# Padding-buffer initialisation and its hand-off to the load queue in the setup of a raw two-layer GNN kernel (GAT, then relational GCN, each with residual and layernorm)

A Trainium2 kernel in raw Bass, reviewed for correctness before it was run.

## The reference

~~~python
import numpy as np
import jax
import jax.numpy as jnp
def _softmax(x, axis=-1):
    return jax.nn.softmax(x, axis=axis)
def _gelu(x):
    return jax.nn.gelu(x, approximate=True)
def _silu(x):
    return jax.nn.silu(x)
def _sigmoid(x):
    return jax.nn.sigmoid(x)
def _layernorm(x, axis=-1, eps=1e-05):
    m = jnp.mean(x, axis=axis, keepdims=True)
    v = jnp.var(x, axis=axis, keepdims=True)
    return (x - m) / jnp.sqrt(v + eps)
def _scatter_add(tgt, idx, src, axis=0):
    return tgt.at[idx].add(src)
def _segment_sum(src, seg, n):
    return jax.ops.segment_sum(src, seg, n)
kernel_name = 'mk_gnn_resnorm_d2_gnn_r32_c1112f'
def setup_inputs(seed: int=0):
    np.random.seed(seed)
    _w = jnp.asarray
    def _rec_inputs():
        import jax
        import jax.numpy as jnp
        _gk = jax.random.key(seed)
        x = -0.0003713 + 1 * jax.random.normal(jax.random.fold_in(_gk, 1), (3125, 128), jnp.float32)
        src = jax.random.randint(jax.random.fold_in(_gk, 2), (100000,), 0, 3125, jnp.int32)
        dst = jax.random.randint(jax.random.fold_in(_gk, 3), (100000,), 0, 3125, jnp.int32)
        _o = jnp.argsort(dst, stable=True)
        src = src[_o]
        dst = dst[_o]
        edge_type_8 = jax.random.randint(jax.random.fold_in(_gk, 13), (100000,), 0, 8, jnp.int32)
        return (x, src, dst, edge_type_8)
    x, src, dst, edge_type_8 = _rec_inputs()
    def _L0_gnn_setup():
        import jax, jax.numpy as jnp
        import numpy as np
        NEG_SLOPE = 0.2
        EPS = 1e-16
        N_NODES = 3125
        N_EDGES = 50000
        D = 128
        H = 4
        C = 32
        L = 3
        def _gat_layer(h, src, dst, Ws, Wd, a_s, a_d, bias):
            N = h.shape[0]
            xs = (h @ Ws).reshape(N, H, C)
            xd = (h @ Wd).reshape(N, H, C)
            alpha_s = jnp.sum(xs * a_s, axis=-1)
            alpha_d = jnp.sum(xd * a_d, axis=-1)
            e = alpha_s[src] + alpha_d[dst]
            e = jax.nn.leaky_relu(e, NEG_SLOPE)
            emax = jax.ops.segment_max(e, dst, num_segments=N)
            ex = jnp.exp(e - emax[dst])
            denom = jax.ops.segment_sum(ex, dst, num_segments=N)
            alpha = ex / (denom[dst] + EPS)
            msg = xs[src] * alpha[:, :, None]
            out = jax.ops.segment_sum(msg, dst, num_segments=N)
            return out.reshape(N, H * C) + bias
        key = jax.random.key(seed)
        ks = jax.random.split(key, 7)
        x = jax.random.normal(ks[0], (N_NODES, D), dtype=jnp.float32)
        edge_index = jax.random.randint(ks[1], (2, N_EDGES), 0, N_NODES, dtype=jnp.int32)
        scale = 1.0 / np.sqrt(D)
        Ws = jax.random.normal(ks[2], (L, D, H * C), dtype=jnp.float32) * scale
        Wd = jax.random.normal(ks[3], (L, D, H * C), dtype=jnp.float32) * scale
        att_s = jax.random.normal(ks[4], (L, H, C), dtype=jnp.float32) * scale
        att_d = jax.random.normal(ks[5], (L, H, C), dtype=jnp.float32) * scale
        b = jnp.zeros((L, H * C), dtype=jnp.float32)
        return {'x': x, 'edge_index': edge_index, 'Ws': Ws, 'Wd': Wd, 'att_s': att_s, 'att_d': att_d, 'b': b}
    _L0_gnn_all = _L0_gnn_setup()
    _L0_gnn_in = {k: v for k, v in _L0_gnn_all.items() if k in ('Ws', 'Wd', 'att_s', 'att_d', 'b')}
    del _L0_gnn_all
    def _L1_gnn_setup():
        import jax, jax.numpy as jnp
        import numpy as np
        N_NODES = 50000
        N_EDGES = 18750
        IN_FEAT = 128
        OUT_FEAT = 128
        NUM_RELS = 8
        key = jax.random.key(seed)
        ks = jax.random.split(key, 9)
        return {'h': jax.random.normal(ks[0], (N_NODES, IN_FEAT), dtype=jnp.float32), 'W': jax.random.normal(ks[1], (NUM_RELS, IN_FEAT, OUT_FEAT), dtype=jnp.float32) * 0.05, 'bias_term': jax.random.normal(ks[2], (NUM_RELS, OUT_FEAT), dtype=jnp.float32) * 0.05, 'gate_weight': jax.random.normal(ks[3], (NUM_RELS, OUT_FEAT, 1), dtype=jnp.float32) * 0.05, 'gate_bias': jax.random.normal(ks[4], (NUM_RELS, 1), dtype=jnp.float32) * 0.05, 'loop_weight': jax.random.normal(ks[5], (IN_FEAT, OUT_FEAT), dtype=jnp.float32) * 0.05, 'src': jax.random.randint(ks[6], (N_EDGES,), 0, N_NODES, dtype=jnp.int32), 'dst': jax.random.randint(ks[7], (N_EDGES,), 0, N_NODES, dtype=jnp.int32), 'rel': jax.random.randint(ks[8], (N_EDGES,), 0, NUM_RELS, dtype=jnp.int32)}
    _L1_gnn_all = _L1_gnn_setup()
    _L1_gnn_in = {k: v for k, v in _L1_gnn_all.items() if k in ('W', 'bias_term', 'gate_weight', 'gate_bias', 'loop_weight')}
    del _L1_gnn_all
    return {'x': x, 'src': src, 'dst': dst, 'edge_type_8': edge_type_8, 'L0_gnn_Ws': _L0_gnn_in['Ws'], 'L0_gnn_Wd': _L0_gnn_in['Wd'], 'L0_gnn_att_s': _L0_gnn_in['att_s'], 'L0_gnn_att_d': _L0_gnn_in['att_d'], 'L0_gnn_b': _L0_gnn_in['b'], 'L1_gnn_W': _L1_gnn_in['W'], 'L1_gnn_bias_term': _L1_gnn_in['bias_term'], 'L1_gnn_gate_weight': _L1_gnn_in['gate_weight'], 'L1_gnn_gate_bias': _L1_gnn_in['gate_bias'], 'L1_gnn_loop_weight': _L1_gnn_in['loop_weight']}
def reference(x, src, dst, edge_type_8, L0_gnn_Ws, L0_gnn_Wd, L0_gnn_att_s, L0_gnn_att_d, L0_gnn_b, L1_gnn_W, L1_gnn_bias_term, L1_gnn_gate_weight, L1_gnn_gate_bias, L1_gnn_loop_weight):
    import jax
    import jax.numpy as jnp
    def _L0_gnn_ref(x, edge_index, Ws, Wd, att_s, att_d, b):
        import jax, jax.numpy as jnp
        import numpy as np
        NEG_SLOPE = 0.2
        EPS = 1e-16
        N_NODES = 3125
        N_EDGES = 50000
        D = 128
        H = 4
        C = 32
        L = 3
        def _gat_layer(h, src, dst, Ws, Wd, a_s, a_d, bias):
            N = h.shape[0]
            xs = (h @ Ws).reshape(N, H, C)
            xd = (h @ Wd).reshape(N, H, C)
            alpha_s = jnp.sum(xs * a_s, axis=-1)
            alpha_d = jnp.sum(xd * a_d, axis=-1)
            e = alpha_s[src] + alpha_d[dst]
            e = jax.nn.leaky_relu(e, NEG_SLOPE)
            emax = jax.ops.segment_max(e, dst, num_segments=N)
            ex = jnp.exp(e - emax[dst])
            denom = jax.ops.segment_sum(ex, dst, num_segments=N)
            alpha = ex / (denom[dst] + EPS)
            msg = xs[src] * alpha[:, :, None]
            out = jax.ops.segment_sum(msg, dst, num_segments=N)
            return out.reshape(N, H * C) + bias
        src = edge_index[0]
        dst = edge_index[1]
        h = x
        for i in range(L):
            h = _gat_layer(h, src, dst, Ws[i], Wd[i], att_s[i], att_d[i], b[i])
            if i < L - 1:
                h = jax.nn.relu(h)
        return h
    def _L1_gnn_ref(h, W, bias_term, gate_weight, gate_bias, loop_weight, src, dst, rel):
        import jax, jax.numpy as jnp
        import numpy as np
        N_NODES = 50000
        N_EDGES = 18750
        IN_FEAT = 128
        OUT_FEAT = 128
        NUM_RELS = 8
        n_nodes = h.shape[0]
        loop_message = h @ loop_weight
        xw = jnp.einsum('ni,rio->rno', h, W)
        msg = xw[rel, src] + bias_term[rel]
        gw = gate_weight[..., 0]
        gate = jax.nn.sigmoid(jnp.sum(msg * gw[rel], axis=-1) + gate_bias[rel, 0])
        agg = jax.ops.segment_sum(msg * gate[:, None], dst, num_segments=n_nodes)
        node_repr = agg + loop_message
        return jax.nn.relu(node_repr)
    edge_index = jnp.stack([src, dst])
    x = _layernorm(x + _L0_gnn_ref(x, edge_index, L0_gnn_Ws, L0_gnn_Wd, L0_gnn_att_s, L0_gnn_att_d, L0_gnn_b), axis=-1)
    x = _layernorm(x + _L1_gnn_ref(x, L1_gnn_W, L1_gnn_bias_term, L1_gnn_gate_weight, L1_gnn_gate_bias, L1_gnn_loop_weight, src, dst, edge_type_8), axis=-1)
    return x
_drawn_inputs = setup_inputs
def setup_inputs(seed=0):
    import zlib
    import numpy as np
    out = dict(_drawn_inputs(seed))
    spreads = {'L0_gnn_b': (0.0, 0.1)}
    factors = {}
    for name, (base, spread) in spreads.items():
        noise = np.random.default_rng([zlib.crc32(name.encode()), seed]).standard_normal(out[name].shape)
        drawn = base * np.exp(spread * noise) if base else spread * noise
        out[name] = jnp.asarray(drawn.astype(out[name].dtype))
    for name, factor in factors.items():
        out[name] = (out[name] * factor).astype(out[name].dtype)
    return out
~~~

## The kernel before

This version failed with a data race:

~~~text
RaceCondition: Single-core race (core 0)
WRITE(x_nm) without proper synchronization with prior op WRITE(x_nm) which is DVE instruction #4, but this WRITE is only synchronized with DVE instructions through #3. The current op is SDMA packets on HWDGE queue of SP (qSPDynamicHW) engines 0 (#10 on engine 0).
Prior Instruction I-3488 : DVE Memset out=[dt.float32@x_nm_set+3072:[[3200, 128], [1, 128]]] mode=Const constant=0 
Current Instruction I-63 :  SP DMACopy out=[dt.float32@x_nm_set+3072:[[3200, 53], [1, 128]]] in=[dt.float32@in_x_dram_set+393216:[[128, 53], [1, 128]]] queue=qSPDynamicHW mode=Copy oob_is_err=True cce_op=AluOpType.bypass single_packet=False ant_dge_precooked=True  update:S[s_xin]+=16
~~~

~~~python
from contextlib import ExitStack
import concourse.bass as bass
from concourse import mybir
F32 = mybir.dt.float32
I32 = mybir.dt.int32
ALU = mybir.AluOpType
ACT = mybir.ActivationFunctionType
AX = mybir.AxisListType.X
ENG = mybir.EngineType
P = 128
N = 3125
E = 100000
D = 128
H = 4
C = D // H
L = 3
NREL = 8
SLOPE = 0.2
EPS_DEN = 1e-16
EPS_LN = 1e-5
W = P // H
J = 4
GE = J * P
GR = 98
G = 2 * GR
NT = (N + P - 1) // P
NP = NT * P
NW = NP // W
PAD_DST = (N + W - 1) // W * W - 1
RING = 14
ITS = G // RING
HALF = RING // 2
LAG_FREE = 10
RW = D + 1 + H
AW = D + 1
BIG = 1e30
FLOOR = 1e15
VB = 512
VMAX = G * (N // W + 1) + 2 * VB
FULL = 2
assert RING * ITS == G and PAD_DST < NP
def filled(t):
    return t + 1 + FULL
def freed(t):
    return t + 1
def build(nc, x, src, dst, et, Ws, Wd, att_s, att_d, gat_b, Wr, rel_b, gate_w, gate_b, loop_w, out):
    with ExitStack() as ctx:
        def sb(name, shape, dt=F32):
            return ctx.enter_context(nc.sbuf_tensor(name, shape, dt))
        def sem(name):
            return ctx.enter_context(nc.semaphore(name))
        xtab = nc.dram_tensor("xtab", (NP, RW), F32).ap()
        gtab = nc.dram_tensor("gtab", (NP * NREL, D), F32).ap()
        vis = nc.dram_tensor("vis", (VMAX,), I32).ap()
        ident = sb("ident", [P, P])
        eye_w = sb("eye_w", [P, W])
        node_no = sb("node_no", [P, NP])
        x_nm = sb("x_nm", [P, NT, D])
        h_fm = sb("h_fm", [P, NP])
        acc = sb("acc", [P, NW * AW])
        ring = sb("ring", [P, RING, J, RW])
        stage = sb("stage", [P, NT, RW])
        dst_e = sb("dst_e", [P, G, J])
        idx_gat = sb("idx_gat", [P, G * J], I32)
        idx_rel = sb("idx_rel", [P, G * J], I32)
        idx_now = sb("idx_now", [P, 2, HALF * J], I32)
        w_gat = sb("w_gat", [P, L, D + H])
        w_now = sb("w_now", [P, D + H])
        wd_sb = sb("wd_sb", [P, L, D])
        ad_w = sb("ad_w", [P, L, H])
        adx_now = sb("adx_now", [P, H, W])
        bias_gat = sb("bias_gat", [P, L])
        relu_floor = sb("relu_floor", [P, L])
        att_bc = sb("att_bc", [P, 2, L, D])
        ad4 = sb("ad4", [P, NW])
        nmax = sb("nmax", [P, NW])
        rden = sb("rden", [P, NW])
        dist = sb("dist", [P, 2, J, W])
        lmask = sb("lmask", [P, 2, J, P])
        ad_col = sb("ad_col", [P, 2])
        relu4 = sb("relu4", [P, GE])
        zt = sb("zt", [P, 2, GE])
        zmax = sb("zmax", [P, 1])
        nmax_new = sb("nmax_new", [P, 2])
        drop = sb("drop", [P, 2])
        pt = sb("pt", [P, 2, GE])
        fade = sb("fade", [P, 2])
        pe_w = sb("pe_w", [P, 2, J, P])
        wr_sb = sb("wr_sb", [P, NREL, D])
        relb_bc = sb("relb_bc", [P, NREL * D])
        gw_bc = sb("gw_bc", [P, NREL * D])
        gateb_bc = sb("gateb_bc", [P, NREL])
        wg = sb("wg", [P, NREL])
        gbias = sb("gbias", [P, NREL])
        gz = sb("gz", [P, 2, NREL])
        ge = sb("ge", [P, 2, NREL])
        gate = sb("gate", [P, 2, NREL])
        loop_sb = sb("loop_sb", [P, D])
        bn6 = sb("bn6", [P, NT, 6])
        mv = sb("mv", [P, NT, 2])
        rstd = sb("rstd", [P, NT])
        vcode = sb("vcode", [P, J], I32)
        vnum = sb("vnum", [P, J])
        ctl_f = sb("ctl_f", [1, 1])
        ctl = sb("ctl", [1, 4], I32)
        incl_i = sb("incl_i", [1, G], I32)
        acc_w = acc[:].rearrange("p (w c) -> p w c", c=AW)
        ring_flat = ring[:].rearrange("p r j c -> p (r j c)")
        diag = ring_flat[:, 0:NP]
        diag_t = ring_flat[:, NP:2 * NP]
        msg = ring_flat[:, 0:2 * NREL * D].rearrange("p (b m) -> p b m", b=2)
        gmsg = ring_flat[:, 2 * NREL * D:4 * NREL * D].rearrange("p (b m) -> p b m", b=2)
        rows_i = [acc[0:GR, k * 1024:(k + 1) * 1024].bitcast(I32).rearrange("p (r e) -> p r e", r=2)
                  for k in range(3)]
        rows_f = [acc[0:GR, (3 + k) * 1024:(4 + k) * 1024].rearrange("p (r e) -> p r e", r=2)
                  for k in range(3)]
        mm = acc[0:GR, 6144:6148]
        mmi = acc[0:GR, 6148:6152].bitcast(I32)
        lo_cnt = acc[0:GR, 6152:6156]
        lo_cnt_x = acc[0:GR, 6156:6156 + 4 * P].rearrange("p (k m) -> p k m", k=4)
        vrow = acc[:, 6700:6700 + 6 * G].rearrange("p (k g) -> p k g", k=6)
        ones_g, incl, off, gap, step_k, lead = (vrow[:, k, :] for k in range(6))
        vge = acc[:, 8000:8000 + J * G].rearrange("p (q g) -> p q g", q=J)
        vwt = acc[:, 8800:8800 + J * G].rearrange("p (q g) -> p q g", q=J)
        fold = acc[:, 9600:9600 + NREL * D]
        vsum = acc[:, 10700:10700 + J]
        ps = [ctx.enter_context(nc.psum_tensor(f"bank{i}", [P, 512], F32)) for i in range(8)]
        ps_scores, ps_w, ps_sum, ps_x = ps[0:2], ps[2:4], ps[4:6], ps[6:8]
        s_const = sem("s_const")
        s_w = sem("s_w")
        s_xin = sem("s_xin")
        s_edge = sem("s_edge")
        s_pad = sem("s_pad")
        s_rows = sem("s_rows")
        s_set = sem("s_set")
        s_setf = sem("s_setf")
        s_lc = sem("s_lc")
        s_ctl = sem("s_ctl")
        s_code = sem("s_code")
        s_vis = sem("s_vis")
        s_ready = sem("s_ready")
        s_now = sem("s_now")
        s_h = sem("s_h")
        s_t = sem("s_t")
        s_tu = sem("s_tu")
        s_ad = sem("s_ad")
        s_adu = sem("s_adu")
        s_tab = sem("s_tab")
        s_zero = sem("s_zero")
        s_idx = sem("s_idx")
        s_row = [sem(f"s_row{k}") for k in range(RING)]
        s_landed = sem("s_landed")
        s_free = sem("s_free")
        s_mask = sem("s_mask")
        s_sc = sem("s_sc")
        s_relu = sem("s_relu")
        s_max = sem("s_max")
        s_p = sem("s_p")
        s_pt = sem("s_pt")
        s_pc = sem("s_pc")
        s_sum = sem("s_sum")
        s_acc = sem("s_acc")
        s_n = sem("s_n")
        s_nu = sem("s_nu")
        s_var = sem("s_var")
        s_root = sem("s_root")
        s_norm = sem("s_norm")
        s_x1 = sem("s_x1")
        s_x1u = sem("s_x1u")
        s_m = sem("s_m")
        s_mu = sem("s_mu")
        s_gz = sem("s_gz")
        s_ge = sem("s_ge")
        s_gate = sem("s_gate")
        s_gm = sem("s_gm")
        s_gt = [sem(f"s_gt{b}") for b in range(2)]
        s_stood = sem("s_stood")
        s_out = sem("s_out")
        block = ctx.enter_context(nc.Block())
        edge_lists = (dst, src, et)
        full_rows = E // GE - GR
        tail = E - (GR + full_rows) * GE
        def stand(eng, s, value):
            eng.wait_ge(s, value)
            eng.sem_inc(s_stood, 1)
        def counts(eng):
            eng.wait_ge(s_ctl, 1)
            n_pairs = eng.value_load(ctl[0:1, 0:1], min_val=G // 2, max_val=VMAX // 2)
            n_visits = eng.value_load(ctl[0:1, 1:2], min_val=G, max_val=VMAX)
            tail = eng.value_load(ctl[0:1, 3:4], min_val=G - 4, max_val=VMAX - 4)
            return n_pairs, n_visits, tail
        def codes(eng, kind, first, n):
            _, got = nc.values_load_multi_w_load_instructions(
                vis[bass.ds(first, n)].rearrange("(a b) -> a b", a=1), engines=[kind], min_val=0,
                max_val=(RING << 15) - 1, skip_runtime_bounds_check_because="made on chip from slot, group and window")
            return got
        MADE = "the codes are made on chip from slot, group and window numbers"
        def slot_of(eng, code):
            return nc.s_assert_within(code >> 15, 0, RING - 1, skip_runtime_bounds_check_because=MADE)
        def group_of(eng, code):
            return nc.s_assert_within((code >> 7) & 255, 0, G - 1, skip_runtime_bounds_check_because=MADE)
        def window_of(eng, code):
            return nc.s_assert_within(code & 127, 0, NW - 1, skip_runtime_bounds_check_because=MADE)
        @block.sync
        def _(sp):
            for k, a in enumerate(edge_lists):
                sp.dma_start(rows_i[k][:, 0, :], a[0:GR * GE].rearrange("(p e) -> p e", e=GE)).then_inc(s_edge, 16)
            sp.wait_ge(s_pad, 1)
            for k, a in enumerate(edge_lists):
                sp.dma_start(rows_i[k][0:full_rows, 1, :],
                             a[GR * GE:(GR + full_rows) * GE].rearrange("(p e) -> p e", e=GE)).then_inc(s_edge, 16)
                sp.dma_start(rows_i[k][full_rows:GR, 1, 0:tail],
                             a[(GR + full_rows) * GE:E].rearrange("(p e) -> p e", p=1)).then_inc(s_edge, 16)
            nf = N // P
            sp.dma_start(x_nm[:, 0:nf, :], x[0:nf * P, :].rearrange("(t p) d -> p t d", p=P)).then_inc(s_xin, 16)
            sp.dma_start(x_nm[0:N - nf * P, nf, :], x[nf * P:N, :]).then_inc(s_xin, 16)
            sp.wait_ge(s_ctl, 1)
            n_blocks = sp.value_load(ctl[0:1, 2:3], min_val=1, max_val=VMAX // VB)
            _, n_visits, _ = counts(sp)
            with sp.Fori(0, n_blocks) as b:
                sp.wait_ge(s_code, b + 1)
                sp.dma_start(vis[bass.ds(b * VB, VB)].rearrange("(p q) -> p q", q=J), vcode[:]).then_inc(s_vis, 16)
            def follow(base, landed0, its0):
                def landed(it, k):
                    sp.wait_ge(s_row[k], (it + its0 + 1) * (16 * J))
                    sp.sem_inc(s_landed, 1)
                def free(g):
                    last = sp.value_load(incl_i[0:1, bass.ds(g, 1)], min_val=1, max_val=VMAX)
                    sp.wait_ge(s_sum, base + last + FULL)
                    sp.sem_inc(s_free, 1)
                for k in range(RING):
                    landed(0, k)
                    if k >= LAG_FREE:
                        free(k - LAG_FREE)
                with sp.Fori(1, ITS) as it:
                    for k in range(RING):
                        landed(it, k)
                        free(it * RING + (k - LAG_FREE))
                for g in range(G - LAG_FREE, G):
                    free(g)
            with sp.Fori(0, L) as l:
                part = NT // 5
                for m in range(5):
                    sp.wait_ge(s_tu, l * NT + part * (m + 1))
                    sp.dma_start(xtab[m * part * P:(m + 1) * part * P, :].rearrange("(t p) c -> p t c", p=P),
                                 stage[:, m * part:(m + 1) * part, :]).then_inc(s_tab, 16)
                follow(l * n_visits, l * G, l * ITS)
            for t in range(NT):
                sp.wait_ge(s_gm, t + 1)
                sp.dma_start(gtab[t * P * NREL:(t + 1) * P * NREL, :].rearrange("(p r) d -> p (r d)", r=NREL),
                             gmsg[:, t % 2, :]).then_inc(s_gt[t % 2], 16)
            follow(n_visits * L, L * G, L * ITS)
            for t0 in range(0, nf, 6):
                t1 = min(t0 + 6, nf)
                sp.wait_ge(s_norm, NT + t1)
                sp.dma_start(out[t0 * P:t1 * P, :].rearrange("(t p) d -> p t d", p=P), x_nm[:, t0:t1, :]).then_inc(s_out, 16)
            sp.wait_ge(s_norm, 2 * NT)
            sp.dma_start(out[nf * P:N, :], x_nm[0:N - nf * P, nf, :]).then_inc(s_out, 16)
            sp.wait_ge(s_out, 16 * ((nf + 5) // 6 + 1))
        @block.gpsimd
        def _(pool):
            pool.memset(ident[:], 0.0).then_inc(s_const, 1)
            pool.wait_ge(s_const, 1)
            pool.affine_select(ident[:], ident[:], [[-1, P]], ALU.not_equal, 1.0, base=0,
                               channel_multiplier=1).then_inc(s_const, 1)
            pool.iota(node_no[:], [[1, NP]], base=0, channel_multiplier=0,
                      allow_small_or_imprecise_dtypes=True).then_inc(s_const, 1)
            pool.iota(vnum[:], [[1, J]], base=0, channel_multiplier=J,
                      allow_small_or_imprecise_dtypes=True).then_inc(s_const, 1)
            def clear(done):
                pool.memset(acc[:], 0.0).then_inc(s_zero, 1)
            def gather(table, idx, width, l):
                with pool.Fori(0, ITS) as it:
                    for half in range(2):
                        pool.wait_ge(s_free, l * G + it * RING + (half * HALF + 1))
                        pool.tensor_copy(idx_now[:, half, :],
                                         idx[:, bass.ds(it * (RING * J) + half * HALF * J, HALF * J)]).then_inc(s_idx, 1)
                        pool.wait_ge(s_idx, (l * ITS + it) * 2 + half + 1)
                        for k in range(half * HALF, (half + 1) * HALF):
                            stand(pool, s_free, l * G + it * RING + (k + 1))
                            for j in range(J):
                                at = (k - half * HALF) * J + j
                                pool.indirect_dma_start(
                                    ring[:, k, j, 0:width], None, table,
                                    bass.IndirectOffsetOnAxis(idx_now[:, half, at:at + 1], 0)).then_inc(s_row[k], 16)
            pool.wait_ge(s_ready, 1)
            pool.wait_ge(s_vis, 16)
            counts(pool)
            with pool.Fori(0, L) as l:
                stand(pool, s_now, l + 1)
                clear(l)
                stand(pool, s_tab, l * 80 + 80)
                gather(xtab, idx_gat, RW, l)
            pool.wait_ge(s_h, L)
            clear(L)
            pool.wait_ge(s_gt[0], 16 * ((NT + 1) // 2))
            pool.wait_ge(s_gt[1], 16 * (NT // 2))
            gather(gtab, idx_rel, D, L)
        @block.scalar
        def _(act):
            act.dma_start(w_gat[:, :, 0:D], Ws.rearrange("l i o -> i l o")).then_inc(s_w, 16)
            act.dma_start(wd_sb[:], Wd.rearrange("l i o -> i l o")).then_inc(s_w, 16)
            act.dma_start(att_bc[:, 0], att_s.rearrange("l h c -> l (h c)").partition_broadcast(P)).then_inc(s_w, 16)
            act.dma_start(att_bc[:, 1], att_d.rearrange("l h c -> l (h c)").partition_broadcast(P)).then_inc(s_w, 16)
            act.dma_start(bias_gat[:], gat_b.rearrange("l d -> d l"), allow_slow_non_contiguous=True).then_inc(s_w, 16)
            act.dma_start(wr_sb[:], Wr.rearrange("r i o -> i r o")).then_inc(s_w, 16)
            act.dma_start(relb_bc[:], rel_b.rearrange("r o -> (r o)").partition_broadcast(P)).then_inc(s_w, 16)
            act.dma_start(gw_bc[:], gate_w.rearrange("r o k -> (r o k)").partition_broadcast(P)).then_inc(s_w, 16)
            act.dma_start(gateb_bc[:], gate_b.rearrange("r k -> (r k)").partition_broadcast(P)).then_inc(s_w, 16)
            act.dma_start(loop_sb[:], loop_w).then_inc(s_w, 16)
            n_pairs, n_visits, tail = counts(act)
            for c in range(FULL):
                for s in (s_relu, s_p, s_pc):
                    act.sem_inc(s, 1)
            def relu(t, b):
                act.wait_ge(s_sc, filled(t))
                act.wait_ge(s_max, filled(t - 1))
                act.activation(relu4[:], ps_scores[b][:], ACT.Relu, bias=ad_col[:, b:b + 1],
                               scale=4.0).then_inc(s_relu, 1)
            def expo(t, b):
                act.wait_ge(s_max, filled(t))
                act.wait_ge(s_pt, freed(t))
                act.wait_ge(s_acc, freed(t))
                act.activation(pt[:, b, :], zt[:, b, :], ACT.Exp, bias=nmax_new[:, b:b + 1])
                act.activation(fade[:, b:b + 1], drop[:, b:b + 1], ACT.Exp).then_inc(s_p, 1)
            def weights(t, b):
                act.wait_ge(s_pt, filled(t))
                act.wait_ge(s_sum, freed(t))
                act.copy(pe_w[:, b].rearrange("p j m -> p (j m)"), ps_w[b][:]).then_inc(s_pc, 1)
            with act.Fori(0, L) as l:
                act.wait_ge(s_now, l + 1)
                for t in range(NT):
                    act.wait_ge(s_t, l * NT + t + 1)
                    act.copy(stage[:, t, 0:D], ps_x[t % 2][:, 0:D])
                    act.copy(stage[:, t, D + 1:RW], ps_x[t % 2][:, D:D + H]).then_inc(s_tu, 1)
                base = l * n_visits
                for b in range(2):
                    relu(base + b, b)
                    expo(base + b, b)
                with act.Fori(1, n_pairs) as i:
                    for b in range(2):
                        weights(base + i * 2 + (b - 2), b)
                        relu(base + i * 2 + b, b)
                        expo(base + i * 2 + b, b)
                for b in range(2):
                    weights(base + tail + (b + 2), b)
            act.wait_ge(s_var, 1)
            act.sqrt(rstd[:], rstd[:]).then_inc(s_root, 1)
            for t in range(NT):
                act.wait_ge(s_x1, t + 1)
                act.copy(h_fm[:, t * P:(t + 1) * P], ps_x[t % 2][:, 0:P]).then_inc(s_x1u, 1)
            for t in range(NT):
                b = t % 2
                act.wait_ge(s_gz, t + 1)
                act.activation(ge[:, b, :], gz[:, b, :], ACT.Exp, scale=-1.0).then_inc(s_ge, 1)
                act.wait_ge(s_gate, t + 1)
                if t >= 2:
                    act.wait_ge(s_gt[b], 16 * (t // 2))
                for r in range(NREL):
                    last = act.activation(gmsg[:, b, r * D:(r + 1) * D], msg[:, b, r * D:(r + 1) * D],
                                          ACT.Copy, scale=gate[:, b, r:r + 1])
                last.then_inc(s_gm, 1)
            act.wait_ge(s_var, 2)
            act.sqrt(rstd[:], rstd[:]).then_inc(s_root, 1)
        @block.tensor
        def _(pe):
            pe.wait_ge(s_const, 2)
            n_set = 0
            def bank():
                nonlocal n_set
                if n_set >= 8:
                    pe.wait_ge(s_setf, n_set - 7)
                n_set += 1
                return ps[(n_set - 1) % 8]
            pe.wait_ge(s_rows, 1)
            for k in range(3):
                for r in range(2):
                    o = bank()
                    for j in range(J):
                        last = pe.transpose(o[:, j * GR:(j + 1) * GR], rows_f[k][:, r, j * P:(j + 1) * P],
                                            ident[0:GR, 0:GR])
                    last.then_inc(s_set, 1)
            pe.wait_ge(s_lc, 1)
            o = bank()
            for k in range(4):
                last = pe.matmul(o[:, k * GR:(k + 1) * GR], lhsT=lo_cnt_x[:, k, :], rhs=ident[0:GR, 0:GR],
                                 start=True, stop=True)
            last.then_inc(s_set, 1)
            pe.wait_ge(s_xin, 32)
            for t0 in range(0, NT, 4):
                o = bank()
                for t in range(t0, min(t0 + 4, NT)):
                    last = pe.transpose(o[:, (t - t0) * P:(t - t0 + 1) * P], x_nm[:, t, :], ident[:])
                last.then_inc(s_set, 1)
            n_pairs, n_visits, tail = counts(pe)
            pe.wait_ge(s_vis, 16)
            for c in range(FULL):
                for s in (s_sc, s_pt, s_sum):
                    pe.sem_inc(s, 1)
            pe.wait_ge(s_ready, 1)
            def scores(t, b):
                pe.wait_ge(s_mask, filled(t))
                pe.wait_ge(s_max, freed(t))
                for j in range(J):
                    last = pe.transpose(ps_scores[b][:, j * P:(j + 1) * P], lmask[:, b, j, :], ident[:])
                last.then_inc(s_sc, 1)
            def turn(t, b):
                pe.wait_ge(s_p, filled(t))
                pe.wait_ge(s_pc, freed(t))
                for j in range(J):
                    last = pe.transpose(ps_w[b][:, j * P:(j + 1) * P], pt[:, b, j * P:(j + 1) * P], ident[:])
                last.then_inc(s_pt, 1)
            def sums(t, b, slot, weights, s_ready_w, width):
                pe.wait_ge(s_ready_w, filled(t))
                pe.wait_ge(s_acc, freed(t))
                for j in range(J):
                    last = pe.matmul(ps_sum[b][:, 0:width], lhsT=weights[:, b, j, :],
                                     rhs=ring_flat[:, bass.ds(slot * (J * RW) + j * RW, width)],
                                     start=(j == 0), stop=(j == J - 1))
                last.then_inc(s_sum, 1)
            with pe.Fori(0, L) as l:
                pe.wait_ge(s_now, l + 1)
                for t in range(NT):
                    if t >= 2:
                        pe.wait_ge(s_tu, l * NT + t - 1)
                    pe.matmul(ps_x[t % 2][:, 0:D + H], lhsT=h_fm[:, t * P:(t + 1) * P], rhs=w_now[:],
                              start=True, stop=True).then_inc(s_t, 1)
                    if t >= 2:
                        pe.wait_ge(s_adu, l * NT + t - 1)
                    pe.matmul(ps_sum[t % 2][:, 0:P], lhsT=adx_now[:].rearrange("p h w -> p (h w)"),
                              rhs=h_fm[:, t * P:(t + 1) * P], start=True, stop=True).then_inc(s_ad, 1)
                pe.wait_ge(s_adu, l * NT + NT)
                base = l * n_visits
                for b in range(2):
                    scores(base + b, b)
                with pe.Fori(1, n_pairs) as i:
                    code = codes(pe, ENG.PE, i * 2 - 2, 2)
                    for b in range(2):
                        turn(base + i * 2 + (b - 2), b)
                        scores(base + i * 2 + b, b)
                        sums(base + i * 2 + (b - 2), b, slot_of(pe, code[b]), pe_w, s_pc, AW)
                code = codes(pe, ENG.PE, tail + 2, 2)
                for b in range(2):
                    turn(base + tail + (b + 2), b)
                    sums(base + tail + (b + 2), b, slot_of(pe, code[b]), pe_w, s_pc, AW)
            pe.wait_ge(s_h, L)
            for t in range(NT):
                if t >= 2:
                    pe.wait_ge(s_nu, t - 1)
                pe.transpose(ps_sum[t % 2][:, 0:P], h_fm[:, t * P:(t + 1) * P], ident[:]).then_inc(s_n, 1)
            for t in range(NT):
                pe.wait_ge(s_norm, t + 1)
                if t >= 2:
                    pe.wait_ge(s_x1u, t - 1)
                pe.transpose(ps_x[t % 2][:, 0:P], x_nm[:, t, :], ident[:]).then_inc(s_x1, 1)
            for t in range(NT):
                b = t % 2
                pe.wait_ge(s_x1u, t + 1)
                if t >= 2:
                    pe.wait_ge(s_mu, t - 1)
                tile = h_fm[:, t * P:(t + 1) * P]
                for q in range(2):
                    pe.matmul(ps[2 * b + q][:], lhsT=tile,
                              rhs=wr_sb[:, q * NREL // 2:(q + 1) * NREL // 2, :].rearrange("p r o -> p (r o)"),
                              start=True, stop=True)
                pe.matmul(ps_sum[b][:, 0:NREL], lhsT=tile, rhs=wg[:], start=True, stop=True).then_inc(s_m, 1)
            base = n_visits * L
            pe.wait_ge(s_mu, NT)
            with pe.Fori(0, n_pairs) as i:
                code = codes(pe, ENG.PE, i * 2, 2)
                for b in range(2):
                    sums(base + i * 2 + b, b, slot_of(pe, code[b]), lmask, s_mask, D)
            pe.wait_ge(s_h, L + 1)
            for t in range(NT):
                if t >= 2:
                    pe.wait_ge(s_nu, NT + t - 1)
                pe.matmul(ps_sum[t % 2][:, 0:D], lhsT=h_fm[:, t * P:(t + 1) * P], rhs=loop_sb[:],
                          start=True, stop=False)
                pe.matmul(ps_sum[t % 2][:, 0:D], lhsT=diag_t[:, t * P:(t + 1) * P], rhs=ident[:],
                          start=False, stop=True).then_inc(s_n, 1)
        @block.vector
        def _(dve):
            dve.memset(rows_i[0][:, 1, :], PAD_DST)
            dve.memset(rows_i[1][:, 1, :], 0)
            dve.memset(rows_i[2][:, 1, :], 0).then_inc(s_pad, 1)
            dve.memset(x_nm[:, NT - 1, :], 0.0)
            dve.wait_ge(s_edge, 16 * 9)
            for k in range(3):
                dve.tensor_copy(rows_f[k][:], rows_i[k][:])
            dve.drain()
            dve.scalar_tensor_tensor(rows_f[2][:], rows_f[1][:], float(NREL), rows_f[2][:], ALU.mult,
                                     ALU.add).then_inc(s_rows, 1)
            dve.tensor_reduce(mm[:, 0:2], rows_f[0][:], AX, ALU.min)
            dve.tensor_reduce(mm[:, 2:4], rows_f[0][:], AX, ALU.max)
            dve.drain()
            dve.tensor_copy(mmi[:], mm[:])
            dve.drain()
            dve.tensor_single_scalar(mmi[:], mmi[:], 5, ALU.arith_shift_right)
            dve.drain()
            dve.tensor_copy(lo_cnt[:], mmi[:])
            dve.drain()
            dve.scalar_tensor_tensor(lo_cnt[:, 2:4], lo_cnt[:, 2:4], 1.0, lo_cnt[:, 0:2], ALU.add, ALU.subtract)
            dve.drain()
            dve.tensor_copy(lo_cnt_x[:], lo_cnt[:].unsqueeze(2).to_broadcast([GR, 4, P])).then_inc(s_lc, 1)
            n_set = 0
            for target in (dst_e[:], idx_gat[:].rearrange("p (g j) -> p g j", j=J),
                           idx_rel[:].rearrange("p (g j) -> p g j", j=J)):
                for r in range(2):
                    dve.wait_ge(s_set, n_set + 1)
                    dve.tensor_copy(target[:, r * GR:(r + 1) * GR, :].rearrange("p g j -> p j g"),
                                    ps[n_set % 8][:, 0:J * GR].rearrange("p (j g) -> p j g", j=J)).then_inc(s_setf, 1)
                    n_set += 1
            dve.memset(ones_g, 1.0)
            dve.memset(step_k, 128.0 + 32768.0)
            dve.drain()
            dve.memset(step_k.rearrange("p (i k) -> p i k", k=RING)[:, :, 0:1], 128.0 - 32768.0 * (RING - 1))
            dve.drain()
            dve.memset(step_k[:, 0:1], 0.0)
            dve.wait_ge(s_set, n_set + 1)
            low, cnt = (ps[n_set % 8][:, k * G:(k + 1) * G] for k in range(2))
            dve.tensor_tensor_scan(incl, ones_g, cnt, 0.0, ALU.mult, ALU.add)
            dve.drain()
            dve.tensor_tensor(off, incl, cnt, ALU.subtract)
            dve.drain()
            dve.tensor_tensor(gap, low, off, ALU.subtract).then_inc(s_setf, 1)
            n_set += 1
            dve.drain()
            dve.tensor_tensor(step_k[:, 1:G], step_k[:, 1:G], gap[:, 1:G], ALU.add)
            dve.tensor_copy(lead[:, 0:1], gap[:, 0:1])
            dve.drain()
            dve.tensor_tensor(step_k[:, 1:G], step_k[:, 1:G], gap[:, 0:G - 1], ALU.subtract)
            dve.tensor_tensor(step_k[:, 0:1], step_k[:, 0:1], lead[:, 0:1], ALU.add)
            dve.tensor_copy(incl_i[:], incl[0:1, :])
            dve.tensor_scalar(ctl_f[:], incl[0:1, G - 1:G], 1.0, None, ALU.add)
            dve.drain()
            dve.tensor_copy(ctl[:, 0:1], ctl_f[:])
            dve.drain()
            dve.tensor_single_scalar(ctl[:, 0:1], ctl[:, 0:1], 1, ALU.arith_shift_right)
            dve.drain()
            dve.tensor_single_scalar(ctl[:, 1:2], ctl[:, 0:1], 2, ALU.mult)
            dve.drain()
            dve.tensor_single_scalar(ctl[:, 2:3], ctl[:, 1:2], VB, ALU.add)
            dve.tensor_copy(incl_i[:, G - 1:G], ctl[:, 1:2])
            dve.drain()
            dve.tensor_single_scalar(ctl[:, 2:3], ctl[:, 2:3], VB.bit_length() - 1, ALU.arith_shift_right)
            dve.drain()
            dve.tensor_single_scalar(ctl[:, 3:4], ctl[:, 1:2], -4, ALU.add).then_inc(s_ctl, 1)
            n_pairs, n_visits, tail = counts(dve)
            n_blocks = dve.value_load(ctl[0:1, 2:3], min_val=1, max_val=VMAX // VB)
            for t0 in range(0, NT, 4):
                m = min(4, NT - t0) * P
                dve.wait_ge(s_set, n_set + 1)
                dve.tensor_copy(h_fm[:, t0 * P:t0 * P + m], ps[n_set % 8][:, 0:m]).then_inc(s_setf, 1)
                n_set += 1
            dve.wait_ge(s_w, 16 * 10)
            fold_l = fold[:, 0:D]
            for l in range(L):
                for k, w, o in ((0, w_gat[:, l, 0:D], w_gat[:, l, D:D + H]), (1, wd_sb[:, l, :], ad_w[:, l, :])):
                    dve.tensor_tensor(fold_l, w, att_bc[:, k, l, :], ALU.mult)
                    dve.drain()
                    dve.tensor_reduce(o, fold_l.rearrange("p (h c) -> p h c", h=H), AX, ALU.add)
                    dve.drain()
            dve.tensor_tensor(fold, wr_sb[:].rearrange("p r o -> p (r o)"), gw_bc[:], ALU.mult)
            dve.drain()
            dve.tensor_reduce(wg[:], fold.rearrange("p (r o) -> p r o", r=NREL), AX, ALU.add)
            dve.drain()
            dve.tensor_tensor(fold, relb_bc[:], gw_bc[:], ALU.mult)
            dve.drain()
            dve.tensor_reduce(gbias[:], fold.rearrange("p (r o) -> p r o", r=NREL), AX, ALU.add)
            dve.drain()
            dve.tensor_tensor(gbias[:], gbias[:], gateb_bc[:], ALU.add)
            dve.memset(relu_floor[:, 0:L - 1], 0.0)
            dve.memset(relu_floor[:, L - 1:L], -3.0e38)
            dve.memset(stage[:, :, D:D + 1], 1.0)
            dve.wait_ge(s_const, 4)
            dve.tensor_reduce(eye_w[:], ident[:].rearrange("p (h n) -> p n h", h=H), AX, ALU.add)
            dve.drain()
            dve.nop().then_inc(s_ready, 1)
            with dve.Fori(0, n_blocks) as b:
                dve.tensor_tensor(vge, vnum[:].unsqueeze(2).to_broadcast([P, J, G]),
                                  off.unsqueeze(1).to_broadcast([P, J, G]), ALU.is_ge)
                dve.drain()
                dve.tensor_tensor(vwt, vge, step_k.unsqueeze(1).to_broadcast([P, J, G]), ALU.mult)
                dve.drain()
                dve.tensor_reduce(vsum, vwt, AX, ALU.add)
                dve.drain()
                dve.tensor_tensor(vcode[:], vsum, vnum[:], ALU.add).then_inc(s_code, 1)
                dve.drain()
                dve.tensor_scalar(vnum[:], vnum[:], float(VB), None, ALU.add)
                stand(dve, s_vis, b * 16 + 16)
                dve.drain()
            for c in range(FULL):
                for s in (s_mask, s_max, s_acc):
                    dve.sem_inc(s, 1)
            def rows_landed(group, l):
                dve.wait_ge(s_landed, group + (l * G + 1))
            def members(group, window, n_rep):
                d = dst_e[:].rearrange("p g j -> p (g j)")[:, bass.ds(group * J, J)]
                n = node_no[:, bass.ds(window * W, W)]
                if n_rep == 1:
                    return (d.unsqueeze(2).to_broadcast([P, J, W]), n.unsqueeze(1).to_broadcast([P, J, W]))
                return (d.unsqueeze(2).unsqueeze(3).to_broadcast([P, J, H, W]),
                        n.unsqueeze(1).unsqueeze(2).to_broadcast([P, J, H, W]))
            def mask(t, b, code, l):
                group, window = group_of(dve, code), window_of(dve, code)
                rows_landed(group, l)
                dve.wait_ge(s_sc, freed(t))
                d, n = members(group, window, 1)
                dve.tensor_tensor(dist[:, b], d, n, ALU.not_equal)
                dve.drain()
                dve.tensor_scalar(dist[:, b], dist[:, b], -BIG, None, ALU.mult)
                dve.wait_ge(s_relu, freed(t))
                dve.tensor_copy(ad_col[:, b:b + 1], ad4[:, bass.ds(window, 1)])
                dve.drain()
                slot = slot_of(dve, code) * (J * RW)
                rows = ring_flat[:, bass.ds(slot, J * RW)].rearrange("p (j c) -> p j c", c=RW)[:, :, D + 1:RW]
                dve.tensor_tensor(lmask[:, b].rearrange("p j (h n) -> p j h n", h=H),
                                  dist[:, b].unsqueeze(2).to_broadcast([P, J, H, W]),
                                  rows.unsqueeze(3).to_broadcast([P, J, H, W]), ALU.add).then_inc(s_mask, 1)
            def maximum(t, b, code):
                dve.wait_ge(s_relu, filled(t))
                stand(dve, s_p, freed(t))
                dve.tensor_tensor_reduce(zt[:, b, :], ps_scores[b][:], relu4[:], SLOPE, -2 * BIG,
                                         ALU.add, ALU.max, zmax[:])
                dve.drain()
                old = nmax[:, bass.ds(window_of(dve, code), 1)]
                dve.scalar_tensor_tensor(nmax_new[:, b:b + 1], zmax[:], -1.0, old, ALU.mult, ALU.min)
                dve.drain()
                dve.tensor_tensor(drop[:, b:b + 1], nmax_new[:, b:b + 1], old, ALU.subtract)
                dve.drain()
                dve.tensor_copy(old, nmax_new[:, b:b + 1]).then_inc(s_max, 1)
                dve.drain()
            def add(t, b, code):
                dve.wait_ge(s_sum, filled(t))
                s = acc[:, bass.ds(window_of(dve, code) * AW, AW)]
                dve.scalar_tensor_tensor(s, s, fade[:, b:b + 1], ps_sum[b][:, 0:AW], ALU.mult,
                                         ALU.add).then_inc(s_acc, 1)
            def to_feature_major(scaled):
                for h in range(H):
                    rows = slice(h * W, (h + 1) * W)
                    o = diag[rows, :].rearrange("p (w c) -> p w c", c=C)
                    s = acc_w[rows, :, h * C:(h + 1) * C]
                    if scaled:
                        dve.tensor_tensor(o, s, rden[rows, :].unsqueeze(2).to_broadcast([W, NW, C]), ALU.mult)
                    else:
                        dve.tensor_copy(o, s)
                dve.drain()
                dve.transpose(diag_t, diag)
                dve.drain()
            with dve.Fori(0, L) as l:
                dve.tensor_copy(w_now[:], w_gat[:, bass.ds(l, 1), :].rearrange("p l o -> p (l o)"))
                dve.tensor_copy(adx_now[:], ad_w[:, bass.ds(l, 1), :].rearrange("p l h -> p (l h)")
                                .unsqueeze(2).to_broadcast([P, H, W])).then_inc(s_now, 1)
                for t in range(NT):
                    dve.wait_ge(s_ad, l * NT + t + 1)
                    picked = relu4[:, 0:P].rearrange("p (w n) -> p w n", n=W)
                    dve.scalar_tensor_tensor(picked, ps_sum[t % 2][:, 0:P].rearrange("p (w n) -> p w n", n=W), 4.0,
                                             eye_w[:].unsqueeze(1).to_broadcast([P, H, W]), ALU.mult,
                                             ALU.mult).then_inc(s_adu, 1)
                    dve.drain()
                    dve.tensor_reduce(ad4[:, t * H:(t + 1) * H], picked, AX, ALU.add)
                    dve.drain()
                dve.memset(nmax[:], FLOOR)
                stand(dve, s_zero, l + 1)
                base = l * n_visits
                code = codes(dve, ENG.DVE, 0, 3)
                mask(base, 0, code[0], l)
                mask(base + 1, 1, code[1], l)
                maximum(base, 0, code[0])
                mask(base + 2, 0, code[2], l)
                maximum(base + 1, 1, code[1])
                last_i = n_pairs - 1
                with dve.Fori(1, last_i) as i:
                    code = codes(dve, ENG.DVE, i * 2 - 2, 5)
                    for b in range(2):
                        mask(base + i * 2 + (b + 1), (b + 1) % 2, code[b + 3], l)
                        maximum(base + i * 2 + b, b, code[b + 2])
                        add(base + i * 2 + (b - 2), b, code[b])
                code = codes(dve, ENG.DVE, tail, 4)
                mask(base + tail + 3, 1, code[3], l)
                maximum(base + tail + 2, 0, code[2])
                add(base + tail + 0, 0, code[0])
                maximum(base + tail + 3, 1, code[3])
                add(base + tail + 1, 1, code[1])
                add(base + tail + 2, 0, code[2])
                add(base + tail + 3, 1, code[3])
                dve.drain()
                dve.tensor_scalar(rden[:], acc_w[:, :, D:D + 1].rearrange("p w c -> p (w c)"), EPS_DEN, None, ALU.add)
                dve.drain()
                dve.reciprocal(rden[:], rden[:])
                dve.drain()
                to_feature_major(True)
                dve.tensor_scalar(h_fm[:], diag_t, bias_gat[:, bass.ds(l, 1)], relu_floor[:, bass.ds(l, 1)],
                                  ALU.add, ALU.max).then_inc(s_h, 1)
                dve.drain()
            def norm(first, relu_first):
                for t in range(NT):
                    dve.wait_ge(s_n, first + t + 1)
                    if relu_first:
                        dve.scalar_tensor_tensor(x_nm[:, t, :], ps_sum[t % 2][:, 0:D], 0.0, x_nm[:, t, :],
                                                 ALU.max, ALU.add).then_inc(s_nu, 1)
                    else:
                        dve.tensor_tensor(x_nm[:, t, :], ps_sum[t % 2][:, 0:D], x_nm[:, t, :],
                                          ALU.add).then_inc(s_nu, 1)
                    dve.drain()
                    dve.bn_stats(bn6[:, t, :], x_nm[:, t, :])
                    dve.drain()
                    dve.bn_aggr(mv[:, t, :], bn6[:, t, :])
                dve.drain()
                dve.tensor_scalar(rstd[:], mv[:, :, 1], EPS_LN, None, ALU.add).then_inc(s_var, 1)
                dve.wait_ge(s_root, 2 if relu_first else 1)
                dve.reciprocal(rstd[:], rstd[:])
                dve.drain()
                for t in range(NT):
                    dve.tensor_scalar(x_nm[:, t, :], x_nm[:, t, :], mv[:, t, 0:1], rstd[:, t:t + 1],
                                      ALU.subtract, ALU.mult).then_inc(s_norm, 1)
            norm(0, False)
            for t in range(NT):
                b = t % 2
                dve.wait_ge(s_m, t + 1)
                if t >= 2:
                    dve.wait_ge(s_gm, t - 1)
                dve.tensor_tensor(gz[:, b, :], ps_sum[b][:, 0:NREL], gbias[:], ALU.add).then_inc(s_gz, 1)
                for q in range(2):
                    last = dve.tensor_tensor(msg[:, b, q * 512:(q + 1) * 512], ps[2 * b + q][:],
                                             relb_bc[:, q * 512:(q + 1) * 512], ALU.add)
                last.then_inc(s_mu, 1)
                dve.wait_ge(s_ge, t + 1)
                dve.tensor_scalar(gate[:, b, :], ge[:, b, :], 1.0, None, ALU.add)
                dve.drain()
                dve.reciprocal(gate[:, b, :], gate[:, b, :]).then_inc(s_gate, 1)
            dve.wait_ge(s_zero, L + 1)
            base = n_visits * L
            def match(t, b, code):
                group = group_of(dve, code)
                rows_landed(group, L)
                dve.wait_ge(s_sum, freed(t))
                d, n = members(group, window_of(dve, code), H)
                dve.tensor_tensor(lmask[:, b].rearrange("p j (h n) -> p j h n", h=H), d, n,
                                  ALU.is_equal).then_inc(s_mask, 1)
            def add_plain(t, b, code):
                dve.wait_ge(s_sum, filled(t))
                s = acc[:, bass.ds(window_of(dve, code) * AW, D)]
                dve.tensor_tensor(s, s, ps_sum[b][:, 0:D], ALU.add).then_inc(s_acc, 1)
                dve.drain()
            code = codes(dve, ENG.DVE, 0, 2)
            for b in range(2):
                match(base + b, b, code[b])
            with dve.Fori(1, n_pairs) as i:
                code = codes(dve, ENG.DVE, i * 2 - 2, 4)
                for b in range(2):
                    add_plain(base + i * 2 + (b - 2), b, code[b])
                    match(base + i * 2 + b, b, code[b + 2])
            code = codes(dve, ENG.DVE, tail + 2, 2)
            for b in range(2):
                add_plain(base + tail + (b + 2), b, code[b])
            to_feature_major(False)
            dve.nop().then_inc(s_h, 1)
            norm(NT, True)
_INS = ["x", "src", "dst", "edge_type_8", "L0_gnn_Ws", "L0_gnn_Wd", "L0_gnn_att_s", "L0_gnn_att_d", "L0_gnn_b",
        "L1_gnn_W", "L1_gnn_bias_term", "L1_gnn_gate_weight", "L1_gnn_gate_bias", "L1_gnn_loop_weight"]
def kernel(**inputs):
    import numpy as _np
    import concourse.bacc as _bacc
    from concourse import mybir as _mybir
    from concourse.bass_utils import run_bass_kernel_spmd as _run
    nc = _bacc.Bacc("TRN2", target_bir_lowering=False, num_devices=1)
    arrays, args = {}, []
    for name in _INS:
        a = _np.ascontiguousarray(inputs[name])
        arrays[f"in_{name}_dram"] = a
        args.append(nc.dram_tensor(f"in_{name}_dram", a.shape, _mybir.dt.from_np(a.dtype), kind="ExternalInput").ap())
    result = nc.dram_tensor("out_0_dram", (N, D), F32, kind="ExternalOutput").ap()
    build(nc, *args, result)
    r = _run(nc, [arrays], core_ids=[0])
    return r.results[0]["out_0_dram"]
~~~

## The change

The kernel runs three GAT layers and one gated relational layer over dst-sorted edges. It gathers source rows into a 14-slot SBUF ring and visits (group, window) pairs in a pipeline across all five engines. The setup memsets the padded edge rows and the last node tile before SP loads the partial rows over them. The change moves the `s_pad` increment to the last of the four memsets, so SP starts those loads only after the `x_nm` tail has been zeroed as well.

~~~diff
--- before.py
+++ after.py
@@ -481,10 +481,10 @@
         @block.vector
         def _(dve):
             dve.memset(rows_i[0][:, 1, :], PAD_DST)
             dve.memset(rows_i[1][:, 1, :], 0)
-            dve.memset(rows_i[2][:, 1, :], 0).then_inc(s_pad, 1)
-            dve.memset(x_nm[:, NT - 1, :], 0.0)
+            dve.memset(rows_i[2][:, 1, :], 0)
+            dve.memset(x_nm[:, NT - 1, :], 0.0).then_inc(s_pad, 1)
             dve.wait_ge(s_edge, 16 * 9)
             for k in range(3):
                 dve.tensor_copy(rows_f[k][:], rows_i[k][:])
             dve.drain()
~~~

## The check

The check is the build for the chip, then a run in the instruction-level simulator with its race detector on. The run must end, and the outputs must be finite and agree with the reference within bounds. The ways it can end:

A. it passes
B. a data race: two accesses to the same memory (SBUF, PSUM or DRAM) that nothing orders, a PSUM bank conflict among them
C. a semaphore race: a wait that different increments can meet, or an increment or clear that is not ordered with a wait and can change what the wait sees
D. deadlock or hang: instructions wait on each other for ever, whether the build finds the cycle, the simulator stops, or the run times out
E. NaN or inf turns up in an output or on the way
F. wrong values: finite, but they differ from the reference by more than the check allows
G. a read of memory that was never written or still holds another tile's data, or an access out of bounds
H. the build refuses the kernel: no space, an operand or instruction that the hardware rules do not allow, or a check of the builder such as low-precision accumulation
I. the chip stops the program with an error

## The review, before the run

**The edited lines.** `s_pad` now rides on `dve.memset(x_nm[:, NT - 1, :], 0.0)`, the fourth DVE instruction. The old report said SP was synchronised "through #3", so an increment on #4 covers all four memsets. SP passes `sp.wait_ge(s_pad, 1)` before both the second-row edge loads and the `x_nm` loads. There is one increment and one waiter. The reported race is closed, and no new cycle appears here because the memsets wait for nothing.

**Setup, checked.**
- `s_edge` gets 3 + 6 = 9 DMAs and DVE waits for 144. `s_xin` is 32 for two DMAs, and `s_w` is 160 for ten.
- Sizes are `full_rows` = 97 and `tail` = 160. The `acc` scratch views do not overlap (rows to 6144, `lo_cnt_x` to 6668, `vrow` to 7876, `vge` to 8784, `vwt` to 9584, `fold` to 10624).
- PSUM setup makes 14 bank uses. `pe.wait_ge(s_setf, n_set - 7)` guards each reuse, and DVE increments `s_setf` after each read, with the seventh on `gap`.
- Codes stay below 2^24. There are at most 294 visits, so `n_blocks` = 1 and `s_vis` ≥ 16 is the complete table.
- DVE read-after-write pairs in the setup are separated by `drain()` or a wait.

**Start of layer 0, checked.**
- `s_now` orders `w_now`, `adx_now` and `h_fm` before PE, and all scratch use of `acc` before the GpSimd clear.
- `ps_x` is guarded by `s_tu`, and `ps_sum` by `s_adu`.
- The five `xtab` stores make `s_tab` = 80, which is what GpSimd waits for.

**Pipeline credits.** The `filled`/`freed` thresholds need FULL = 2 initial increments. ACT gives them to `s_relu`, `s_p`, `s_pc`. PE gives them to `s_sc`, `s_pt`, `s_sum`. DVE gives them to `s_mask`, `s_max`, `s_acc`. Those nine are consistent.

**The ring, the least trusted place.** GpSimd waits before it fills any slot: `pool.wait_ge(s_free, l * G + it * RING + (half * HALF + 1))`. With `l` = 0, `it` = 0, `half` = 0 this is `s_free` ≥ 1. For group g the threshold is l·G + g + 1. Reuse of a slot needs only group g − 14 to have been freed. The formula is therefore right only if `s_free` starts with RING = 14 credits.

No such credit exists. The only increment of `s_free` is `sp.sem_inc(s_free, 1)` inside `free`; `stand` increments `s_stood` instead. In `follow`, SP first runs `landed(0, 0)`, which is `sp.wait_ge(s_row[k], ...)` with value 64. It reaches the first `free` only after `landed(0, 10)`, because of `if k >= LAG_FREE`. `free` then also waits on `s_sum` for a finished visit.

State at that point in layer 0:
- GpSimd has cleared `acc`, passed `s_tab`, and waits for `s_free` ≥ 1 with the value 0.
- SP waits for `s_row[0]` ≥ 64 with the value 0, since no gather has been issued.
- DVE is in `mask` and waits for `s_landed` ≥ 1, which only SP raises.
- PE is in `scores` and waits for `s_mask` ≥ 3 with the value 2.
- ACT is in `relu` and waits for `s_sc` ≥ 3 with the value 2.

GpSimd waits on SP and SP waits on GpSimd. The cycle does not depend on timing or data. It matches the Trainium skill's page "Debugging Trainium Hangs", which lists an unsatisfiable set of semaphore waits as a first cause of a kernel-level hang. The old race stopped the run at the early `x_nm` load, before any gather was attempted, so the earlier report says nothing about this stretch.

**What could come first.** Only a fault in the setup or the layer-0 projection could beat the stall. The remaining candidate is a race report on `stage`, where DVE writes the ones column and SP reads it. It is ordered through DVE `s_now`, ACT `s_tu`, then SP. Numerics, NaN and output bounds are never reached.

Chances: A 3%, B 4%, C 2%, D 88%, E 0.5%, F 0.5%, G 1%, H 0.5%, I 0.5%.

Forecast: D

## The result

The version deadlocked.

~~~text
DeadlockException: Deadlock detected!
simulate(): machine quiescent with 5 timeline(s) still parked — deadlock:
  core 0 I-151: parked on SemWait { wait: SyncWait { sync_type: semaphore, id: 122, ant_name: Some("s_row0"), wait_mode: sem_ge_reg, wait_value: None, wait_reg: Some("SP_tmp_148") }, receive_overhead_ns: 0 }
  core 0 I-2133: parked on SemWait { wait: SyncWait { sync_type: semaphore, id: 139, ant_name: Some("s_sc"), wait_mode: sem_ge_reg, wait_value: None, wait_reg: Some("Activation_tmp_2129") }, receive_overhead_ns: 4 }
  core 0 I-2828: parked on SemWait { wait: SyncWait { sync_type: semaphore, id: 138, ant_name: Some("s_mask"), wait_mode: sem_ge_reg, wait_value: None, wait_reg: Some("PE_tmp_2824") }, receive_overhead_ns: 12 }
  core 0 I-5342: parked on SemWait { wait: SyncWait { sync_type: semaphore, id: 137, ant_name: Some("s_free"), wait_mode: sem_ge_reg, wait_value: None, wait_reg: Some("Pool_tmp_1427") }, receive_overhead_ns: 8 }
  core 0 I-5402: parked on SemWait { wait: SyncWait { sync_type: semaphore, id: 136, ant_name: Some("s_landed"), wait_mode: sem_ge_reg, wait_value: None, wait_reg: Some("DVE_tmp_3889") }, receive_overhead_ns: 11 }
  Core 0: SP waits for PL, PL waits for SP.
  The program has branches, so an instruction said to be still to come may never run.
  Core 0: SP is stuck at I-151 (EventSemaphore, just after kernel.py:245): s_row0 (Sem122) is 0 and must be >= 64. PL I-1450 (DMACopy, kernel.py:283) would add 16, but comes 5 instructions after I-5342, where PL is stuck; 7 more instructions would add to it.
  Core 0: PL is stuck at I-5342 (FusedRegOps, just before kernel.py:276): s_free (Sem137) is 0 and must be >= 1. SP I-188 (EventSemaphore, just before kernel.py:228) would add 1, but comes 15 instructions after I-151, where SP is stuck; 55 more instructions would add to it.
  Core 0: ACT is stuck at I-2133 (RegisterAlu, just before kernel.py:318): s_sc (Sem139) is 2 and must be >= 3. PE I-2833 (Matmult, kernel.py:405) would add 1, but comes 4 instructions after I-2828, where PE is stuck; 3 more instructions would add to it.
  Core 0: DVE is stuck at I-5402 (FusedRegOps): s_landed (Sem136) is 0 and must be >= 1. SP I-151 (EventSemaphore, just after kernel.py:245) would add 1, but SP is stuck at it; 55 more instructions would add to it.
  Core 0: PE is stuck at I-2828 (RegisterAlu, just before kernel.py:405): s_mask (Sem138) is 2 and must be >= 3. DVE I-3921 (TensorTensor, kernel.py:617) would add 1, but comes 11 instructions after I-5402, where DVE is stuck; 9 more instructions would add to it.
~~~

## The repair

A later version passed the same check. Against the failing version:

~~~diff
--- before.py
+++ after.py
@@ -220,6 +220,7 @@
             with sp.Fori(0, n_blocks) as b:
                 sp.wait_ge(s_code, b + 1)
                 sp.dma_start(vis[bass.ds(b * VB, VB)].rearrange("(p q) -> p q", q=J), vcode[:]).then_inc(s_vis, 16)
+            sp.sem_inc(s_free, RING)
             def follow(base, landed0, its0):
                 def landed(it, k):
                     sp.wait_ge(s_row[k], (it + its0 + 1) * (16 * J))
~~~

## Why

**The fault.** The semaphore `s_free` counts free slots in the gather ring, and it starts at 0, although all 14 slots are empty at the start. GpSimd's thresholds assume that the empty ring has already been counted.

**The arithmetic.** In `gather`, the wait before each half is `pool.wait_ge(s_free, l * G + it * RING + (half * HALF + 1))`. Each slot then has its own `stand(pool, s_free, l * G + it * RING + (k + 1))`. Group g of layer l therefore needs l·G + g + 1. Slot reuse only requires that the group 14 places earlier has been freed. The threshold and the requirement agree only if the count begins at RING = 14.

The only line that raises `s_free` is `sp.sem_inc(s_free, 1)` in `free`. The helper `stand` waits on its argument but increments `s_stood`.

**Order of events, layer 0.** With l, it and half all 0, GpSimd needs `s_free` ≥ 1. In its code this wait stands before the `indirect_dma_start` calls that raise `s_row[k]`.

In SP's code, `follow` calls `landed(0, k)` from k = 0. The first call waits for `s_row[0]` ≥ (0 + 0 + 1) · 64 = 64. The first `free` comes only at k = 10, behind `if k >= LAG_FREE`, so it stands after eleven `landed` waits.

Each side's increment lies behind its own wait. The tool reports the same: "s_row0 (Sem122) is 0 and must be >= 64" for SP, "s_free (Sem137) is 0 and must be >= 1" for PL, and "SP waits for PL, PL waits for SP."

**The other three engines follow from this.**
- DVE waits in `rows_landed` for `s_landed` ≥ 1, which SP raises only after its `s_row` wait.
- PE waits in `scores` for `s_mask` ≥ `filled(0)` = 0 + 1 + 2 = 3. It holds 2, the FULL credits from DVE.
- ACT waits in `relu` for `s_sc` ≥ 3. It holds 2, the credits from PE.

These credits show the pattern that `s_free` lacked. The nine pipeline semaphores receive their initial counts, and the ring semaphore received none.

**The change under review.** Moving `s_pad` to the fourth memset has nothing to do with the deadlock. The earlier race was not reported again, and the run got as far as the first gather. The `s_free` lines are the same in the kernel before the change, whose run stopped on the race.

**The repair.** Its one added line, `sp.sem_inc(s_free, RING)`, runs once on SP, after the `vis` loop and before the layer loop. It gives GpSimd 14 credits, so groups 0 to 13 can be gathered without any `free`. SP then gets through `landed(0, 0)` to `landed(0, 13)` and frees groups 0 to 3 on the way.

Group 14 needs `s_free` ≥ 15, which is 14 credits plus one freed group. SP has freed four groups by the time it waits for group 14 to land. In later trips, when SP waits for group g it has freed through group g − 11, and GpSimd needs only g − 14.

The credit is given once, and the l·G term carries the offset across layers. G = 196 is 14 · 14, so slot numbers also line up at each layer's start.

This is a cure. The credit states how many slots are really free, and the waits still hold back any slot whose previous group has not been consumed. The later version passed the same check, values included.

**Not settled.** The runs do not show whether the `s_free` fault alone would have stopped a version with the old `s_pad` placement and the race detector off (not run).

## On a chip

Yes: the two waits block each other in program order whatever the timing, so a chip would stall at the first gather until the execution timeout. This rests on the code and on the Trainium skill's page "Debugging Trainium Hangs", which lists an unsatisfiable set of semaphore waits as a cause of kernel hangs; no chip run is shown.

## The review in hindsight

The review was right, in both letter and cause. The deciding step was to put numbers into GpSimd's first ring wait and then look for every increment of that semaphore: "No such credit exists. The only increment of `s_free` is `sp.sem_inc(s_free, 1)` inside `free`". It checked that `stand` raises `s_stood` rather than its argument, which closes the one tempting false source.

It then placed SP's `landed(0, 0)` before the first `free` in code order, so the cycle was shown to be independent of timing. The stuck waits it listed for all five engines, and the present values it gave for four of them, agree with the tool's report. Its statement that the formula needs RING = 14 starting credits is what the repair adds.

It also saw that the earlier race report said nothing about this stretch, so fixing that race could not be taken as evidence for the rest.

## What to carry to other kernels

For every ring or pipeline semaphore, evaluate the first wait on the first trip with real numbers and list the increments that can run before it. If the threshold counts the empty slots as already free, look for an explicit starting credit equal to their number. When a change removes the first reported failure, trace the code behind the point where the old run stopped, because that run never tested it. Where several semaphores get starting credits, check that each semaphore whose formula assumes one is on the list.
